# A change to a kernel

A Trainium2 kernel in Tile. Each change is traced through the code before it is run; then its result is given, and at the end why.

## The inputs

From the reference program:

~~~python
kernel_name = 'mk_conv_preact_d4_conv_nchw64_d9e0af'
~~~

The reference program's inputs, by name, type and shape:

~~~text
x: float32 [16, 64, 128, 128]
L0_conv_conv_w: float32 [64, 64]
L2_conv_W: float32 [64, 64, 3, 3]
L2_conv_b: float32 [64]
L3_conv_w_bin: float32 [64, 64, 3, 3]
L3_conv_w1x1: float32 [64, 64, 1, 1]
L3_conv_b1x1: float32 [64]
L3_conv_gamma: float32 [64]
L3_conv_beta: float32 [64]
~~~

## The kernel

This version passes the check below.

~~~python
from contextlib import ExitStack
import numpy as np
import concourse.bass as bass
import concourse.tile as tile
from concourse import mybir
from concourse._compat import with_exitstack
F32 = mybir.dt.float32
AF = mybir.ActivationFunctionType
ALU = mybir.AluOpType
AX = mybir.AxisListType
B, C, H, W = 16, 64, 128, 128
P = 128
HW = H * W
HH = H // 2
NP = H // 2
R = 8
NS = HH // R
EARLY = 3
CP = 4
GN_EPS = 1e-5
BN_EPS = 1e-5
TO_SLOTS = [(0, 0, 1, 0), (0, 1, 0, 0), (0, 1, 1, 1), (1, 0, 0, 1), (1, 0, 1, 2), (1, 1, 0, 2)]
TO_PAIRS = [(0, 0, 0, 1), (0, 0, 1, 0), (0, 1, 0, 0), (1, 0, 1, 2), (1, 1, 0, 2), (1, 1, 1, 1)]
PLANE = NP * W
def single(table, n):
    for o in range(2):
        planes = [i for m, i, half, _ in table if (m, half) == (n, o)]
        if len(planes) == 1:
            return o, planes[0]
NAMES = [("I", P), ("same", P), ("hsame", P), ("gavg", P), ("gmean", P), ("bnavg", P), ("Id", C), ("q", 1),
         ("keep0", 1), ("keep1", 1), ("lower", 1), ("upper", 1)]
AT = {}
K_END = 0
for _n, _w in NAMES:
    AT[_n] = (K_END, K_END + _w)
    K_END += _w
class InOrder:
    def __init__(self, tc, engine):
        self.tc, self.engine = tc, engine
    def __getattr__(self, name):
        call = getattr(self.engine, name)
        def ordered(*args, **kwargs):
            return self.tc.keep_in_program_order(call(*args, **kwargs))
        return ordered
def constants():
    k = np.zeros((P, K_END), np.float32)
    p = np.arange(P)
    ch = p % C
    def put(name, a):
        k[:, AT[name][0]:AT[name][1]] = a
    same = ch[:, None] == ch[None, :]
    pair = ch[:, None] // 2 == ch[None, :] // 2
    put("I", np.eye(P))
    put("same", same)
    put("hsame", 0.5 * same)
    put("gavg", 0.25 * pair)
    put("gmean", pair / (2.0 * HW))
    put("bnavg", (ch[:, None] == (p // 2)[None, :]) / (B * HW))
    put("Id", ch[:, None] == np.arange(C)[None, :])
    put("q", 0.25)
    put("keep0", (~((ch >= C // 4) & (ch < C // 2)))[:, None])
    put("keep1", (~(ch < C // 4))[:, None])
    put("lower", (p < C)[:, None])
    put("upper", (p >= C)[:, None])
    return k
@with_exitstack
def tile_kernel(ctx: ExitStack, tc: tile.TileContext, x, cw_h, w2_t, b2, wbin_t, w1_t, b1, gamma, beta, consts, out):
    nc = tc.nc
    pe, dve, act, sp, pool = (InOrder(tc, e) for e in (nc.tensor, nc.vector, nc.scalar, nc.sync, nc.gpsimd))
    PSUM = bass.MemoryType.PSUM
    cpool = ctx.enter_context(tc.tile_pool(name="cpool", bufs=1))
    dram = ctx.enter_context(tc.tile_pool(name="dram", bufs=1, space=bass.MemoryType.DRAM))
    small = ctx.enter_context(tc.tile_pool(name="small", bufs=4))
    kc = cpool.tile([P, K_END], F32, name="kc")
    nc.sync.dma_start(kc, consts)
    def k(name):
        return kc[:, AT[name][0]:AT[name][1]]
    def load_const(src, shape, name):
        t = cpool.tile(shape, F32, name=name)
        nc.sync.dma_start(t, src)
        return t
    cwh = load_const(cw_h, [P, C], "cwh")
    b2_sb = load_const(b2, [P, 1], "b2_sb")
    b1_sb = load_const(b1, [P, 1], "b1_sb")
    gamma_sb = load_const(gamma, [P, 1], "gamma_sb")
    beta_sb = load_const(beta, [P, 1], "beta_sb")
    bn_sum = cpool.tile([P, B * NS], F32, name="bn_sum")
    bn_sq = cpool.tile([P, B * NS], F32, name="bn_sq")
    x2_d = [dram.tile([W + 2 * C * PLANE + W], F32, name=f"x2_d{b}") for b in range(B)]
    x3_d = [dram.tile([C * HW], F32, name=f"x3_d{b}") for b in range(B)]
    y_d = [dram.tile([C * HW], F32, name=f"y_d{b}") for b in range(B)]
    def flat(ap):
        return ap.rearrange("p j w -> p (j w)")
    def halves(d, h, r0, n):
        v = d[0:C * HW].rearrange("(c r) -> c r", r=HW)
        return v[:, (h * HH + r0) * W:(h * HH + r0 + n) * W]
    def pairs(d, s):
        return d.rearrange("(c j s w) -> c j s w", j=NP, s=2, w=W)[:, :, s, :]
    def planes(d, shift=0):
        return d[W + shift:W + shift + 2 * C * PLANE].rearrange("(p j w) -> p j w", j=NP, w=W)
    with ExitStack() as ph:
        wpool = ph.enter_context(tc.tile_pool(name="wpool", bufs=1))
        xin = ph.enter_context(tc.tile_pool(name="xin", bufs=2))
        work = ph.enter_context(tc.tile_pool(name="work", bufs=2))
        ring = ph.enter_context(tc.tile_pool(name="ring", bufs=2))
        stp = ph.enter_context(tc.tile_pool(name="stp", bufs=2))
        ps_two = ph.enter_context(tc.tile_pool(name="ps_two", bufs=2, space=PSUM))
        ps_one = ph.enter_context(tc.tile_pool(name="ps_one", bufs=1, space=PSUM))
        ps_po = ph.enter_context(tc.tile_pool(name="ps_po", bufs=1, space=PSUM))
        ps_g = ph.enter_context(tc.tile_pool(name="ps_g", bufs=1, space=PSUM))
        ps_sm = ph.enter_context(tc.tile_pool(name="ps_sm", bufs=1, space=PSUM))
        def sv(name, n=1):
            return small.tile([P, n], F32, tag=name, name=name)
        bank = ps_sm.tile([P, 512], F32, name="bank")
        turn = [0]
        def sm(n, rows=P):
            if n > 8:
                return bank[0:rows, P:P + n]
            turn[0] = (turn[0] + 1) % 16
            return bank[0:rows, 8 * turn[0]:8 * turn[0] + n]
        xw = wpool.tile([P, W // 2, C + 1, 2], F32, name="xw")
        nc.gpsimd.memset(xw[:, :, C, :], 1.0)
        xh = wpool.tile([P, 3, R + 2, W + 2], F32, name="xh")
        nc.gpsimd.memset(xh, 0.0)
        junk = wpool.tile([P, R * W], mybir.dt.bfloat16, name="junk")
        wbd = wpool.tile([P, P], F32, name="wbd")
        nc.gpsimd.memset(wbd, 0.0)
        w2 = wpool.tile([P, 3, 3, P], F32, name="w2")
        w3 = wpool.tile([P, 3, 3, P], F32, name="w3")
        nc.gpsimd.memset(w2, 0.0)
        nc.gpsimd.memset(w3, 0.0)
        for slot, i, o, ky in TO_SLOTS:
            nc.scalar.dma_start(w2[i * C:(i + 1) * C, slot, :, o * C:(o + 1) * C], w2_t[:, ky])
        w0 = wpool.tile([P, P], F32, name="w0")
        nc.gpsimd.memset(w0, 0.0)
        wb = work.tile([P, R + 1, W + 2], F32, tag="u", name="wb")
        wb = flat(wb)[0:C, 0:9 * C].rearrange("p (y x c) -> p y x c", y=3, x=3)
        w1 = work.tile([P, R, W + 2], F32, tag="e", name="w1", bufs=1)[0:C, 0, 0:C]
        nc.scalar.dma_start(wb, wbin_t)
        nc.scalar.dma_start(w1, w1_t)
        for ky in range(3):
            pw = sm(3 * C, rows=C).rearrange("p (k c) -> p k c", k=3)
            for kx in range(3):
                nc.tensor.matmul(pw[:, kx, :], wb[:, ky, kx, :], w1, start=True, stop=True)
            for slot, i, o, kk in TO_PAIRS:
                if kk == ky:
                    nc.vector.tensor_copy(w3[i * C:(i + 1) * C, slot, :, o * C:(o + 1) * C], pw)
        packed = {}
        for name, w, table in (("pk2", w2, TO_SLOTS), ("pk3", w3, TO_PAIRS)):
            nc.vector.tensor_add(w[:, 2], w[:, 0], w[:, 1])
            packed[name] = wpool.tile([P, 2, C], F32, name=name)
            for n in range(2):
                o, i = single(table, n)
                for kx, half in ((1, i), (0, 1 - i)):
                    nc.vector.tensor_copy(
                        packed[name][half * C:(half + 1) * C, n], w[i * C:(i + 1) * C, n, kx, o * C:(o + 1) * C]
                    )
        diffs, twins = {}, {}
        for name in ("d2", "d3"):
            diffs[name] = wpool.tile([P, 2, CP, W + 2], F32, name=name)
            nc.gpsimd.memset(diffs[name], 0.0)
            twins[name] = wpool.tile([P, 2, CP, W + 2], F32, name=f"q{name}")
            nc.gpsimd.memset(twins[name], 0.0)
        chains = []
        def tick():
            for c in list(chains):
                if next(c, chains) is chains:
                    chains.remove(c)
        def rstd(mE, eps):
            me = sv("me", 2)
            dve.tensor_copy(me, mE)
            nv = sv("nv")
            dve.scalar_tensor_tensor(nv, me[:, 0:1], me[:, 0:1], me[:, 1:2], op0=ALU.mult, op1=ALU.subtract)
            var = sv("var")
            dve.tensor_scalar(var, nv, -1.0, eps, op0=ALU.mult, op1=ALU.add)
            yield
            sd = sv("sd")
            act.activation(sd, var, AF.Sqrt)
            yield
            r0 = sv("r0")
            dve.reciprocal(r0, sd)
            e = sv("e")
            dve.scalar_tensor_tensor(e, var, r0, r0, op0=ALU.mult, op1=ALU.mult)
            dve.tensor_scalar(e, e, -0.5, 1.5, op0=ALU.mult, op1=ALU.add)
            r = sv("r")
            dve.tensor_mul(r, r0, e)
            return r, me[:, 0:1]
        def coefficients(st, avg, put):
            s2 = sv("s2", 2)
            dve.tensor_reduce(s2, st, axis=AX.X, op=ALU.add)
            pm = sm(2)
            pe.matmul(pm, k(avg), s2, start=True, stop=True)
            yield
            r, mean = yield from rstd(pm, GN_EPS)
            co = sv("co", 2)
            dve.tensor_copy(co[:, 0:1], r)
            dve.scalar_tensor_tensor(co[:, 1:2], mean, -1.0, r, op0=ALU.mult, op1=ALU.mult)
            put(co)
        lead = {}
        def gram_chain(b, pg):
            gs = stp.tile([P, C + 1], F32, tag="gs", name=f"gs_{b}", bufs=1)
            dve.tensor_copy(gs, pg)
            gd = sm(C + 1)
            pe.matmul(gd, k("same"), gs, start=True, stop=True)
            yield
            g = stp.tile([P, C + 1], F32, tag="g", name=f"g_{b}", bufs=1)
            dve.tensor_scalar_mul(g, gd, 1.0 / HW)
            mu = g[:, C:C + 1]
            st = sv("st0", 2)
            dve.tensor_copy(st[:, 0:1], mu)
            junk0 = stp.tile([P, C], F32, tag="junk0", name=f"junk0_{b}", bufs=1)
            dve.scalar_tensor_tensor(
                junk0, g[:, 0:C], 1.0, k("Id"), op0=ALU.mult, op1=ALU.mult, accum_out=st[:, 1:2]
            )
            pm = sm(2)
            pe.matmul(pm, k("gavg"), st, start=True, stop=True)
            yield
            r, mean = yield from rstd(pm, GN_EPS)
            vv = sv("vv", 5)
            dve.tensor_scalar_mul(vv[:, 0:1], mu, -1.0)
            dve.tensor_sub(vv[:, 1:2], mu, mean)
            dve.tensor_copy(vv[:, 2:3], mu)
            dve.tensor_sub(vv[:, 3:4], mu, mean)
            dve.tensor_scalar_mul(vv[:, 4:5], mean, -1.0)
            pr = sm(2 * P, rows=2)
            pe.matmul(pr[:, 0:P], vv[:, 0:2], k("hsame"), start=True, stop=True)
            pe.matmul(pr[:, P:2 * P], vv[:, 2:4], k("hsame"), start=True, stop=True)
            yield
            rw = stp.tile([2, 2 * P], F32, tag="rw", name=f"rw_{b}", bufs=1)
            dve.tensor_copy(rw, pr)
            yield
            pc = sm(C)
            pe.matmul(pc, rw[:, 0:P], rw[:, P:P + C], start=True, stop=True)
            yield
            cs = stp.tile([P, 2, C], F32, tag="cs", name=f"cs_{b}", bufs=1)
            for s in range(2):
                dve.tensor_add(cs[:, s, :], pc, g[:, 0:C])
            rc = stp.tile([P, C], F32, tag="rc", name=f"rc_{b}", bufs=1)
            dve.tensor_scalar(rc, cwh, r, 0.5, op0=ALU.mult, op1=ALU.mult)
            csf = cs.rearrange("p s c -> p (s c)")
            pq = sm(C)
            pe.matmul(pq, csf, rc, start=True, stop=True)
            yield
            r2 = sv("r2")
            dve.tensor_mul(r2, r, r)
            for s in range(2):
                rows = slice(s * C, (s + 1) * C)
                dve.tensor_scalar_mul(wbd[rows, rows], pq[rows], r2[rows])
            ad = stp.tile([P, C], F32, tag="ad", name=f"ad_{b}", bufs=1)
            dve.scalar_tensor_tensor(ad, pq, r2, k("Id"), op0=ALU.mult, op1=ALU.add)
            abd = stp.tile([P, P], F32, tag="abd", name=f"abd_{b}", bufs=EARLY + 3)
            dve.tensor_add(abd, wbd, k("I"))
            yield
            pd = sm(C + 3)
            pe.matmul(pd[:, 0:C], csf, ad, start=True, stop=True)
            pe.matmul(pd[:, C:C + 2], abd, vv[:, 2:4], start=True, stop=True)
            pe.matmul(pd[:, C + 2:C + 3], wbd, vv[:, 4:5], start=True, stop=True)
            yield
            pp = stp.tile([P, 2, C], F32, tag="pp", name=f"pp_{b}", bufs=1)
            for s in range(2):
                dve.tensor_mul(pp[:, s, :], pd[:, 0:C], ad)
            av = sv("av", 3)
            dve.tensor_copy(av, pd[:, C:C + 3])
            pk = sm(1)
            pe.matmul(pk, pp.rearrange("p s c -> p (s c)"), k("q"), start=True, stop=True)
            yield
            bias = sv("bias")
            dve.tensor_copy(bias, av[:, 2:3])
            st1 = sv("st1", 2)
            dve.tensor_add(st1[:, 0:1], av[:, 0:1], bias)
            t = sv("t1")
            dve.scalar_tensor_tensor(t, av[:, 1:2], av[:, 1:2], pk, op0=ALU.mult, op1=ALU.subtract)
            dve.scalar_tensor_tensor(
                st1[:, 1:2], st1[:, 0:1], st1[:, 0:1], t, op0=ALU.mult, op1=ALU.subtract
            )
            pm = sm(2)
            pe.matmul(pm, k("gavg"), st1, start=True, stop=True)
            yield
            r, mean = yield from rstd(pm, GN_EPS)
            co = stp.tile([P, 4], F32, tag="co1", name=f"co1_{b}", bufs=EARLY + 3)
            dve.tensor_copy(co[:, 0:1], r)
            dve.tensor_sub(co[:, 1:2], bias, mean)
            dve.tensor_mul(co[:, 1:2], co[:, 1:2], r)
            dve.reciprocal(co[:, 2:3], r)
            dve.tensor_copy(co[:, 3:4], mean)
            lead[b] = abd, co
        class Gram:
            first, last = 0, NS + 1
            def __init__(self, b):
                self.b, self.xr, self.w = b, {}, 0
            def at(self, i, q):
                b = self.b
                CG = C // 8
                if i < NS:
                    if q == 0 and i != 1:
                        for m in range(i + (1 if i == 2 else 2) if i else 0, min(i + 3, NS)):
                            t = xin.tile([P, CG, W], F32, tag="xr", name=f"xr_{b}_{m}", bufs=3)
                            sp.dma_start(t, x[b].rearrange("c h w -> h c w")[:, m * CG:(m + 1) * CG, :])
                            self.xr[m] = t
                    if q == 3 and i > 0:
                        for m in (0, 1) if i == 1 else (i,):
                            act.copy(
                                xw[:, :, m * CG:(m + 1) * CG, :].rearrange("p w c t -> p c w t"),
                                self.xr.pop(m).rearrange("p c (w t) -> p c w t", t=2),
                            )
                    return
                n = 4 * (i - NS) + q
                if n == 0:
                    self.pg = ps_g.tile([P, CP, W], F32, tag="g", name=f"pg_{b}")[:, 0, 0:C + 1]
                for _ in range(22 if n < 4 else 20 if n < 6 else 0):
                    w = self.w
                    s = w % 2
                    pe.matmul(
                        self.pg[s * C:(s + 1) * C, :], xw[:, w // 2, 0:C, s], xw[:, w // 2, :, s],
                        start=(w < 2), stop=(w >= W - 2),
                    )
                    self.w += 1
                if n == 6:
                    chains.append(gram_chain(b, self.pg))
        lo, hi = slice(0, C), slice(C, P)
        def cols(o):
            return slice(o * C, (o + 1) * C)
        coefs2, coefs3 = {}, {}
        class Front:
            first, last = -3, NS
            def __init__(self, b):
                self.b, self.xs, self.po, self.x2 = b, {}, {}, {}
                self.st = stp.tile([P, 2, NS], F32, tag="st2", name=f"st2_{b}")
            def chunk(self, i):
                return xh[:, (self.b * NS + i) % 3]
            def normalized(self, dst, src, rows=slice(0, P)):
                act.activation(dst, src, AF.Identity, bias=self.co[rows, 1:2], scale=self.co[rows, 0:1])
            def load(self, i):
                b = self.b
                t = xin.tile([P, R, W], F32, tag="x", name=f"x_{b}_{i}")
                for h in range(2):
                    sp.dma_start(flat(t[h * C:(h + 1) * C]), halves(x[b].rearrange("c h w -> (c h w)"), h, i * R, R))
                self.xs[i] = t
            def mix(self, i, g):
                po = ps_po.tile([P, CP, W], F32, tag="po", name=f"po_{self.b}_{i}_{g}")
                for o in (0, 1) if g == 0 else (1, 0):
                    pe.matmul(
                        po[cols(o)], self.abd[:, cols(o)], self.xs[i][:, g * CP:(g + 1) * CP, :], start=True, stop=True
                    )
                self.po[i, g] = po
            def prepare(self, i, g):
                po = self.po[i, g]
                self.normalized(self.chunk(i)[:, 1 + g * CP:1 + (g + 1) * CP, 1:1 + W], po)
                if g == 0 and i > 0:
                    self.normalized(self.chunk(i - 1)[:, R + 1, 1:1 + W], po[:, 0, :])
                if g == 1 and i + 1 < NS:
                    self.normalized(self.chunk(i + 1)[:, 0, 1:1 + W], po[:, CP - 1, :])
            def at(self, i, q):
                b = self.b
                if q == 0:
                    if i == -3:
                        self.xe = xin.tile([P, W], F32, tag="xe", name=f"xe_{b}", bufs=1)
                        sp.dma_start(self.xe[lo], x[b][:, HH, :])
                        sp.dma_start(self.xe[hi], x[b][:, HH - 1, :])
                        sp.dma_start(x2_d[b][0:W].rearrange("(p w) -> p w", p=1), w0[0:1, 0:W])
                    if i + 3 < NS:
                        self.load(i + 3)
                    if -1 <= i < NS - 1:
                        self.prepare(i + 1, 1)
                    if 1 <= i:
                        self.store(i - 1)
                        act.activation(
                            junk.rearrange("p (j w) -> p j w", w=W), self.x2.pop(i - 1), AF.Square,
                            accum_out=self.st[:, 1, i - 1:i],
                        )
                    if i == NS:
                        chains.append(coefficients(self.st, "gmean", lambda co: coefs2.update({b: co})))
                if q == 1 and -2 <= i < NS - 2:
                    if i == -2:
                        self.abd, self.co = lead.pop(b)
                        self.pe = ps_g.tile([P, CP, W], F32, tag="g", name=f"pe_{b}")[:, 0, :]
                        pe.matmul(self.pe, self.abd, self.xe, start=True, stop=True)
                    self.mix(i + 2, 0)
                if q == 2:
                    if i == -2:
                        nc.gpsimd.memset(self.chunk(0)[lo, 0, :], 0.0)
                        self.normalized(self.chunk(0)[hi, 0, 1:1 + W], self.pe[hi], hi)
                        self.pel = small.tile([P, W], F32, tag="pel", name=f"pel_{b}", bufs=1)
                        self.normalized(self.pel[lo], self.pe[lo], lo)
                    if i == NS - 2:
                        nc.gpsimd.memset(self.chunk(NS - 1)[hi, R + 1, :], 0.0)
                        act.copy(self.chunk(NS - 1)[lo, R + 1, 1:1 + W], self.pel[lo])
                if 0 <= i < NS:
                    self.sobel(i, q)
                if q == 2 and -2 <= i < NS - 2:
                    self.prepare(i + 2, 0)
                if q == 3 and -2 <= i < NS - 2:
                    self.mix(i + 2, 1)
                    self.xs.pop(i + 2)
            def sobel(self, i, q):
                b = self.b
                v = self.chunk(i)
                if q == 0:
                    self.u = work.tile([P, R + 1, W + 2], F32, tag="u", name=f"u_{b}_{i}")
                    self.e = work.tile([P, R, W + 2], F32, tag="e", name=f"e_{b}_{i}", bufs=1)
                    dve.scalar_tensor_tensor(
                        self.u, v[:, 1:R + 2, :], 3.0, v[:, 0:R + 1, :], op0=ALU.mult, op1=ALU.add
                    )
                    dve.tensor_sub(self.e, v[:, 2:R + 2, :], v[:, 0:R, :])
                h, p = self.u[:, 0:R, :], self.e[:, :, 0:W + 1]
                gx, gy = h[:, :, 0:W], p[:, :, 0:W]
                if q == 1:
                    dve.scalar_tensor_tensor(h, h, 3.0, self.u[:, 1:R + 1, :], op0=ALU.mult, op1=ALU.add)
                    dve.scalar_tensor_tensor(p, self.e[:, :, 1:W + 2], 3.0, p, op0=ALU.mult, op1=ALU.add)
                    dve.tensor_sub(gx, h[:, :, 2:W + 2], gx)
                if q == 2:
                    act.activation(gx, gx, AF.Abs)
                    dve.scalar_tensor_tensor(gy, gy, 3.0, p[:, :, 1:W + 1], op0=ALU.mult, op1=ALU.add)
                if q == 3:
                    act.activation(gy, gy, AF.Abs)
                    x2 = gx
                    dve.scalar_tensor_tensor(
                        x2, v[:, 1:1 + R, 1:1 + W], self.co[:, 2:3], gx, op0=ALU.mult, op1=ALU.add
                    )
                    dve.scalar_tensor_tensor(
                        x2, gy, self.co[:, 3:4], x2, op0=ALU.add, op1=ALU.add, accum_out=self.st[:, 0, i:i + 1]
                    )
                    self.x2[i] = x2
            def store(self, i):
                d = planes(x2_d[self.b]).rearrange("(c s) j w -> c s j w", s=2)
                for h in range(2):
                    for s in range(2):
                        j0 = (h * HH + i * R) // 2
                        sp.dma_start(
                            d[:, s, j0:j0 + R // 2, :],
                            self.x2[i][h * C:(h + 1) * C].rearrange("p (j s) w -> p s j w", s=2)[:, s],
                        )
        def by_parity(t):
            v = t[:, 0:R, :].rearrange("p (j s) w -> p s j w", s=2)
            return v[:, 0], v[:, 1]
        def difference(d, t, n=R):
            even, odd = by_parity(t)
            after = t[:, 1:R + 1, :].rearrange("p (j s) w -> p s j w", s=2)[:, 1]
            m = n // 2
            dve.tensor_sub(d[:, 0, 0:m, 1:1 + W], even[:, 0:m], odd[:, 0:m])
            dve.tensor_sub(d[:, 1, 0:m, 1:1 + W], after[:, 0:m], odd[:, 0:m])
        def taps(o, p, wts, srcs, pad=0):
            made = []
            for kx in (1, 0, 2):
                o0, o1 = (0, W) if kx == 1 else (1, W) if kx == 0 else (0, W - 1)
                for wt, src in zip(wts, srcs):
                    made.append((
                        p[cols(o), :, o0:o1], wt[:, kx, cols(o)], src[:, :, o0 + kx - 1 + pad:o1 + kx - 1 + pad]
                    ))
            return made
        def issue(halves, first=0):
            n = [0, 0]
            o = first
            while n[0] < len(halves[0]) or n[1] < len(halves[1]):
                if n[o] < len(halves[o]):
                    dst, wt, src = halves[o][n[o]]
                    n[o] += 1
                    pe.matmul(dst, wt, src, start=(n[o] == 1), stop=(n[o] == len(halves[o])))
                o = 1 - o
        def products(p, wts, srcs):
            issue([taps(o, p, wts, srcs) for o in range(2)])
        def shared(p, wt, t, m=CP):
            products(p[:, 0:m], [wt[:, 2]], [by_parity(t)[1][:, 0:m]])
        def own(p, n, table, wt, name, m=CP):
            d, q, pk = diffs[name][:, n, 0:m], twins[name][:, n, 0:m], packed[f"pk{name[1]}"][:, n]
            o, _ = single(table, n)
            some = [None, None]
            some[1 - o] = taps(1 - o, p[:, 0:m], [wt[:, n]], [d], 1)
            some[o] = [
                (p[cols(o), 0:m], pk, q[:, :, 1:1 + W]),
                (p[cols(o), 0:m, 0:W - 1], wt[:, n, 2, cols(o)], d[:, :, 2:1 + W]),
            ]
            issue(some, 1 - o)
        tiles3 = {}
        class Layer2:
            first, last = -2, NS
            def __init__(self, b):
                self.b, self.v, self.res, self.p = b, {}, {}, {}
                self.st = stp.tile([P, 2, NS], F32, tag="st3", name=f"st3_{b}")
                tiles3[b] = []
            def load(self, i):
                b = self.b
                t = ring.tile([P, R + 1, W], F32, tag="v2", name=f"v2_{b}_{i}", bufs=3)
                parts = [(i * R, 0, R + 1)] if i + 1 < NS else [(i * R, 0, R), (0, R, 1)]
                for c0, c1, shift in ((0, C // 4, 1), (C // 4, C // 2, -1), (C // 2, C, 0)):
                    src = planes(x2_d[b], shift).rearrange("(c s) j w -> s c j w", s=2)
                    for j, at, n in parts:
                        for s in range(2):
                            sp.dma_start(flat(t[s * C + c0:s * C + c1, at:at + n]), flat(src[s, c0:c1, j:j + n, :]))
                self.v[i] = t
            def load_residual(self, i):
                b = self.b
                t = ring.tile([P, R, W], F32, tag="xr2", name=f"xr2_{b}_{i}")
                src = planes(x2_d[b]).rearrange("(c s) j w -> c s j w", s=2)
                sp.dma_start(flat(t[hi]), flat(src[:, 1, i * R:(i + 1) * R, :]))
                parts = [(i * R + 1, 0, R)] if i + 1 < NS else [(i * R + 1, 0, R - 1), (0, R - 1, 1)]
                for j, at, n in parts:
                    sp.dma_start(flat(t[lo, at:at + n]), flat(src[:, 0, j:j + n, :]))
                self.res[i] = t
            def store(self, i):
                d, t = x3_d[self.b], tiles3[self.b][i]
                for s in range(2):
                    v = pairs(d, 1)[:, i * R:(i + 1) * R, :].rearrange("c (n s) w -> c s n w", s=2)
                    sp.dma_start(v[:, s], t[hi, s])
                for s in range(2):
                    j = i * R + 1 + s
                    m = CP if i + 1 < NS or s == 0 else CP - 1
                    if j + 2 * m <= NP:
                        v = pairs(d, 0)[:, j:j + 2 * m, :].rearrange("c (n s) w -> c s n w", s=2)[:, 0]
                    else:
                        v = pairs(d, 0)[:, j - 1:j - 1 + 2 * m, :].rearrange("c (n s) w -> c s n w", s=2)[:, 1]
                    sp.dma_start(v, t[lo, s, 0:m])
                if i + 1 == NS:
                    sp.dma_start(pairs(d, 0)[:, 0:1, :], t[lo, 1, CP - 1:CP])
            def twin(self):
                d, q = diffs["d2"], twins["d2"]
                for n in range(2):
                    _, i = single(TO_SLOTS, n)
                    pool.dma_start(flat(q[cols(i), n]), flat(d[cols(i), n]))
                    pool.dma_start(
                        flat(q[cols(1 - i), n])[:, 1:CP * (W + 2)], flat(d[cols(i), n])[:, 0:CP * (W + 2) - 1]
                    )
            def at(self, i, q):
                b = self.b
                closing = i + 1 == NS
                m = CP - 1 if closing else CP
                if q == 0:
                    if i + 2 < NS:
                        self.load(i + 2)
                    if 1 <= i:
                        x3 = tiles3[b][i - 1]
                        two = self.p.pop(i - 1)[0]
                        dve.scalar_tensor_tensor(
                            x3.rearrange("p s j w -> p (s j w)"), two.rearrange("p s j w -> p (s j w)"), 1.0,
                            x3.rearrange("p s j w -> p (s j w)"), op0=ALU.mult, op1=ALU.add,
                            accum_out=self.st[:, 0, i - 1:i],
                        )
                    if 0 <= i < NS:
                        difference(diffs["d2"], self.v[i], R if i + 1 < NS else R - 2)
                        self.twin()
                if q == 1:
                    if -1 <= i < NS - 1:
                        self.load_residual(i + 1)
                    if 1 <= i:
                        act.activation(
                            junk, tiles3[b][i - 1].rearrange("p s j w -> p (s j w)"), AF.Square,
                            accum_out=self.st[:, 1, i - 1:i],
                        )
                    if i == NS:
                        chains.append(coefficients(self.st, "gmean", lambda co: coefs3.update({b: co})))
                if q == 2:
                    if -1 <= i < NS - 1:
                        if i == -1:
                            self.co = coefs2.pop(b)
                        t = self.v[i + 1]
                        act.activation(t, t, AF.Identity, bias=self.co[:, 1:2], scale=self.co[:, 0:1])
                        act.mul(t[:, :, 0:1], t[:, :, 0:1], k("keep0"))
                        act.mul(t[:, :, W - 1:W], t[:, :, W - 1:W], k("keep1"))
                    if 0 <= i < NS:
                        t = self.v[i]
                        one = ps_one.tile([P, CP, W], F32, tag="one", name=f"one2_{b}_{i}")
                        two = ps_two.tile([P, 2, CP, W], F32, tag="two", name=f"two2_{b}_{i}")
                        self.p[i] = two, one
                        shared(one, w2, t, m)
                        if closing:
                            pe.matmul(one[:, m, :], w0, t[:, R, :], start=True, stop=True)
                        own(two[:, 0], 0, TO_SLOTS, w2, "d2", m)
                        if closing:
                            products(
                                two[:, 0, m:CP], [w2[:, 0], w2[:, 1]], [t[:, R - 2:R - 1, :], t[:, R - 1:R, :]]
                            )
                    if 1 <= i:
                        self.store(i - 1)
                if q == 3:
                    if 0 <= i < NS:
                        t = self.v.pop(i)
                        two, one = self.p[i]
                        own(two[:, 1], 1, TO_SLOTS, w2, "d2", m)
                        if closing:
                            p = two[:, 1, m:CP]
                            issue([taps(0, p, [w2[:, 1]], [t[:, R:R + 1, :]]), taps(1, p, [w2[:, 0]], [t[:, R - 1:R, :]])])
                        x3 = ring.tile([P, 2, CP, W], F32, tag="x3", name=f"x3_{b}_{i}", bufs=NS + 2)
                        tiles3[b].append(x3)
                        for s, res in enumerate(by_parity(self.res.pop(i))):
                            dve.scalar_tensor_tensor(x3[:, s], one, b2_sb, res, op0=ALU.add, op1=ALU.add)
        class Layer3:
            first, last = -1, NS
            def __init__(self, b):
                self.b, self.v, self.p, self.y = b, {}, {}, {}
            def prepare(self, i):
                b, tiles = self.b, tiles3[self.b]
                t = ring.tile([P, R + 1, W], F32, tag="v3", name=f"v3_{b}_{i}")
                self.v[i] = t
                def norm(dst, src, co):
                    act.activation(dst, src, AF.Identity, bias=co[:, 1:2], scale=co[:, 0:1])
                if i == 0:
                    self.co = coefs3.pop(b)
                    self.edge = {}
                    for half in ("lower", "upper"):
                        self.edge[half] = sv(f"edge_{half}", 2)
                        dve.tensor_scalar_mul(self.edge[half], self.co, k(half))
                    norm(t[:, 0, :], tiles[NS - 1][:, 1, CP - 1, :], self.edge["lower"])
                else:
                    norm(t[:, 0, :], tiles[i - 1][:, 1, CP - 1, :], self.co)
                v = t[:, 1:R + 1, :].rearrange("p (n s) w -> p s n w", s=2)
                norm(v[:, 0], tiles[i][:, 0], self.co)
                m = CP if i + 1 < NS else CP - 1
                norm(v[:, 1, 0:m], tiles[i][:, 1, 0:m], self.co)
                if m < CP:
                    norm(t[:, R, :], tiles[i][:, 1, m, :], self.edge["upper"])
            def twin(self):
                d, q = diffs["d3"], twins["d3"]
                for n in range(2):
                    _, i = single(TO_PAIRS, n)
                    act.copy(q[cols(i), n, :, 1:1 + W], d[cols(i), n, :, 1:1 + W])
                    act.copy(q[cols(1 - i), n, :, 2:2 + W], d[cols(i), n, :, 1:1 + W])
            def at(self, i, q):
                b = self.b
                n = b * NS + i
                if q == 0 and 0 <= i < NS:
                    t = self.v[i]
                    one = ps_one.tile([P, CP, W], F32, tag="one", name=f"one3_{b}_{i}")
                    two = ps_two.tile([P, 2, CP, W], F32, tag="two", name=f"two3_{b}_{i}")
                    self.p[i] = two, one
                    shared(one, w3, t)
                    own(two[:, 0], 0, TO_PAIRS, w3, "d3")
                if q == 1:
                    if 0 <= i < NS:
                        two, one = self.p[i]
                        own(two[:, 1], 1, TO_PAIRS, w3, "d3")
                        self.v.pop(i)
                        self.c = ring.tile([P, CP * W], F32, tag="c3", name=f"c3_{b}_{i}", bufs=1)
                        act.activation(self.c, flat(one), AF.Identity, bias=b1_sb)
                    if i + 1 < NS:
                        self.prepare(i + 1)
                    if 1 <= i:
                        y = self.y.pop(i - 1)
                        for s in range(2):
                            for z in range(2):
                                v = pairs(y_d[b], s)[:, (i - 1) * R:i * R, :].rearrange("c (n z) w -> c z n w", z=2)
                                sp.dma_start(v[:, z], y[s * C:(s + 1) * C, z])
                if q == 2:
                    if 0 <= i < NS:
                        y = ring.tile([P, 2, CP, W], F32, tag="y", name=f"y_{b}_{i}")
                        self.y[i] = y
                        two = self.p.pop(i)[0].rearrange("p s j w -> p s (j w)")
                        dve.scalar_tensor_tensor(
                            y.rearrange("p s j w -> p s (j w)"), two, 1.0,
                            self.c.unsqueeze(1).to_broadcast([P, 2, CP * W]),
                            op0=ALU.mult, op1=ALU.add, accum_out=bn_sum[:, n:n + 1],
                        )
                    if i + 1 < NS:
                        difference(diffs["d3"], self.v[i + 1])
                if q == 3:
                    if i + 1 < NS:
                        self.twin()
                    if 0 <= i < NS:
                        act.activation(
                            junk, self.y[i].rearrange("p s j w -> p (s j w)"), AF.Square,
                            accum_out=bn_sq[:, n:n + 1],
                        )
        starts = ((Layer3, 36), (Layer2, 26), (Front, 15))
        live = {}
        def run(stage, b, i, q):
            if 0 <= b < B and stage.first <= i <= stage.last:
                if (stage, b) not in live:
                    live[stage, b] = stage(b)
                live[stage, b].at(i, q)
        pace = {}
        at = 0
        for b in range(B):
            half = 1 <= b <= 2 * EARLY
            pace[b] = at, 2 if half else 1
            at += NS // 2 if half else NS if b else NS + 2
        for step in range(8 * (B - 1) + 36 + NS + 1):
            for q in range(4):
                for stage, at in starts:
                    for b in range(B):
                        run(stage, b, step - at - NS * b, q)
                for b in range(B):
                    at, n = pace[b]
                    for m in range(n):
                        v = 4 * n * (step - at) + n * q + m
                        run(Gram, b, v // 4, v % 4)
                tick()
        while chains:
            tick()
    ps_sm = ctx.enter_context(tc.tile_pool(name="ps_bn", bufs=1, space=PSUM))
    mv = cpool.tile([P, 2], F32, name="mv")
    dve.tensor_reduce(mv[:, 0:1], bn_sum, axis=AX.X, op=ALU.add)
    dve.tensor_reduce(mv[:, 1:2], bn_sq, axis=AX.X, op=ALU.add)
    pm = ps_sm.tile([P, 2], F32, name="pm_bn")
    pe.matmul(pm, k("bnavg"), mv, start=True, stop=True)
    me = cpool.tile([P, 2], F32, name="me_bn")
    dve.tensor_copy(me, pm)
    var = cpool.tile([P, 1], F32, name="var_bn")
    dve.scalar_tensor_tensor(var, me[:, 0:1], me[:, 0:1], me[:, 1:2], op0=ALU.mult, op1=ALU.subtract)
    dve.tensor_scalar(var, var, -1.0, BN_EPS, op0=ALU.mult, op1=ALU.add)
    sd = cpool.tile([P, 1], F32, name="sd_bn")
    act.activation(sd, var, AF.Sqrt)
    r0 = cpool.tile([P, 1], F32, name="r0_bn")
    dve.reciprocal(r0, sd)
    e = cpool.tile([P, 1], F32, name="e_bn")
    dve.scalar_tensor_tensor(e, var, r0, r0, op0=ALU.mult, op1=ALU.mult)
    dve.tensor_scalar(e, e, -0.5, 1.5, op0=ALU.mult, op1=ALU.add)
    sc = cpool.tile([P, 1], F32, name="sc")
    dve.tensor_mul(sc, r0, e)
    dve.tensor_mul(sc, sc, gamma_sb)
    sh = cpool.tile([P, 1], F32, name="sh")
    dve.tensor_mul(sh, me[:, 0:1], sc)
    dve.tensor_sub(sh, beta_sb, sh)
    io = ctx.enter_context(tc.tile_pool(name="io", bufs=6))
    N = 16 * W
    NQ = HH * W // N
    parts = [(b, q) for b in range(B) for q in range(NQ)]
    loaded = {}
    def whole(d, q):
        return d.rearrange("(p n) -> p n", p=P)[:, q * N:(q + 1) * N]
    def fetch(n):
        if n < len(parts):
            b, q = parts[n]
            yt = io.tile([P, N], F32, tag="yt", name=f"yt_{b}_{q}")
            sp.dma_start(yt, whole(y_d[b], q))
            rt = io.tile([P, N], F32, tag="rt", name=f"rt_{b}_{q}")
            sp.dma_start(rt, whole(x3_d[b], q))
            loaded[n] = yt, rt
    for n in range(4):
        fetch(n)
    for n, (b, q) in enumerate(parts):
        fetch(n + 4)
        yt, rt = loaded.pop(n)
        act.activation(yt, yt, AF.Relu, bias=sh, scale=sc)
        dve.scalar_tensor_tensor(rt, yt, 255.0, rt, op0=ALU.min, op1=ALU.add)
        sp.dma_start(whole(out[b].rearrange("c h w -> (c h w)"), q), rt)
def kernel(x, L0_conv_conv_w, L2_conv_W, L2_conv_b, L3_conv_w_bin, L3_conv_w1x1, L3_conv_b1x1, L3_conv_gamma,
           L3_conv_beta):
    import concourse.bacc as bacc
    from concourse.bass_utils import run_bass_kernel_spmd
    def laid(a):
        return np.ascontiguousarray(a)
    def both(a):
        return laid(np.tile(np.asarray(a).reshape(C, -1), (2, 1)))
    def twice(a):
        return laid(np.repeat(np.asarray(a).reshape(C, -1), 2, axis=0))
    given = {
        "x": laid(x),
        "cw_h": both(np.asarray(L0_conv_conv_w).T),
        "w2_t": laid(np.asarray(L2_conv_W).transpose(1, 2, 3, 0)),
        "b2": both(L2_conv_b),
        "wbin_t": laid(np.asarray(L3_conv_w_bin).transpose(0, 2, 3, 1)),
        "w1_t": laid(np.asarray(L3_conv_w1x1).reshape(C, C).T),
        "b1": both(L3_conv_b1x1),
        "gamma": twice(L3_conv_gamma),
        "beta": twice(L3_conv_beta),
        "consts": constants(),
    }
    nc = bacc.Bacc("TRN2", target_bir_lowering=False, num_devices=1)
    args = {
        n: nc.dram_tensor(f"in_{n}", a.shape, mybir.dt.from_np(a.dtype), kind="ExternalInput").ap()
        for n, a in given.items()
    }
    out = nc.dram_tensor("out_0", (B, C, H, W), F32, kind="ExternalOutput").ap()
    with tile.TileContext(nc) as tc:
        tile_kernel(tc, **args, out=out)
    res = run_bass_kernel_spmd(nc, [{f"in_{n}": a for n, a in given.items()}], core_ids=[0])
    return res.results[0]["out_0"]
~~~

## The check

Each version is built for the chip and then run in the instruction-level simulator with its race detector on. The run must end, and the outputs must be finite and agree with the reference within bounds. A version can fail by a data race, a semaphore race, a deadlock, NaN or inf, wrong values, a read of memory that it has not written, or a refusal by the build. The simulator fills memory that was never written with NaN and refuses most reads of bytes that still belong to an earlier tile. Tile gives a tile its slot at its first write; tiles of one tag take their slots in the order in which the code first writes them, while other ready work may be reordered; a deadlock over slots is found when the kernel is built.

## Change 1, to the kernel above

~~~diff
--- before.py
+++ after.py
@@ -111,6 +111,13 @@
         ps_sm = ph.enter_context(tc.tile_pool(name="ps_sm", bufs=1, space=PSUM))
         def sv(name, n=1):
             return small.tile([P, n], F32, tag=name, name=name)
+        def cols(o):
+            return slice(o * C, (o + 1) * C)
+        last = [1]
+        def small_product(dst, wt, src):
+            for o in (1 - last[0], last[0]):
+                pe.matmul(dst[cols(o)], wt[:, cols(o)], src, start=True, stop=True)
+            last[0] = o
         bank = ps_sm.tile([P, 512], F32, name="bank")
         turn = [0]
         def sm(n, rows=P):
@@ -173,7 +180,6 @@
             dve.scalar_tensor_tensor(nv, me[:, 0:1], me[:, 0:1], me[:, 1:2], op0=ALU.mult, op1=ALU.subtract)
             var = sv("var")
             dve.tensor_scalar(var, nv, -1.0, eps, op0=ALU.mult, op1=ALU.add)
-            yield
             sd = sv("sd")
             act.activation(sd, var, AF.Sqrt)
             yield
@@ -185,11 +191,12 @@
             r = sv("r")
             dve.tensor_mul(r, r0, e)
             return r, me[:, 0:1]
-        def coefficients(st, avg, put):
+        def coefficients(st, put):
             s2 = sv("s2", 2)
             dve.tensor_reduce(s2, st, axis=AX.X, op=ALU.add)
+            yield
             pm = sm(2)
-            pe.matmul(pm, k(avg), s2, start=True, stop=True)
+            small_product(pm, k("gmean"), s2)
             yield
             r, mean = yield from rstd(pm, GN_EPS)
             co = sv("co", 2)
@@ -200,8 +207,10 @@
         def gram_chain(b, pg):
             gs = stp.tile([P, C + 1], F32, tag="gs", name=f"gs_{b}", bufs=1)
             dve.tensor_copy(gs, pg)
+            if b > 1:
+                yield
             gd = sm(C + 1)
-            pe.matmul(gd, k("same"), gs, start=True, stop=True)
+            small_product(gd, k("same"), gs)
             yield
             g = stp.tile([P, C + 1], F32, tag="g", name=f"g_{b}", bufs=1)
             dve.tensor_scalar_mul(g, gd, 1.0 / HW)
@@ -212,8 +221,10 @@
             dve.scalar_tensor_tensor(
                 junk0, g[:, 0:C], 1.0, k("Id"), op0=ALU.mult, op1=ALU.mult, accum_out=st[:, 1:2]
             )
+            if b > 1:
+                yield
             pm = sm(2)
-            pe.matmul(pm, k("gavg"), st, start=True, stop=True)
+            small_product(pm, k("gavg"), st)
             yield
             r, mean = yield from rstd(pm, GN_EPS)
             vv = sv("vv", 5)
@@ -222,13 +233,16 @@
             dve.tensor_copy(vv[:, 2:3], mu)
             dve.tensor_sub(vv[:, 3:4], mu, mean)
             dve.tensor_scalar_mul(vv[:, 4:5], mean, -1.0)
+            if b > 1:
+                yield
             pr = sm(2 * P, rows=2)
             pe.matmul(pr[:, 0:P], vv[:, 0:2], k("hsame"), start=True, stop=True)
             pe.matmul(pr[:, P:2 * P], vv[:, 2:4], k("hsame"), start=True, stop=True)
             yield
             rw = stp.tile([2, 2 * P], F32, tag="rw", name=f"rw_{b}", bufs=1)
             dve.tensor_copy(rw, pr)
-            yield
+            if b > 1:
+                yield
             pc = sm(C)
             pe.matmul(pc, rw[:, 0:P], rw[:, P:P + C], start=True, stop=True)
             yield
@@ -238,8 +252,10 @@
             rc = stp.tile([P, C], F32, tag="rc", name=f"rc_{b}", bufs=1)
             dve.tensor_scalar(rc, cwh, r, 0.5, op0=ALU.mult, op1=ALU.mult)
             csf = cs.rearrange("p s c -> p (s c)")
+            if b > 1:
+                yield
             pq = sm(C)
-            pe.matmul(pq, csf, rc, start=True, stop=True)
+            small_product(pq, csf, rc)
             yield
             r2 = sv("r2")
             dve.tensor_mul(r2, r, r)
@@ -250,19 +266,22 @@
             dve.scalar_tensor_tensor(ad, pq, r2, k("Id"), op0=ALU.mult, op1=ALU.add)
             abd = stp.tile([P, P], F32, tag="abd", name=f"abd_{b}", bufs=EARLY + 3)
             dve.tensor_add(abd, wbd, k("I"))
-            yield
+            if b > 1:
+                yield
             pd = sm(C + 3)
-            pe.matmul(pd[:, 0:C], csf, ad, start=True, stop=True)
-            pe.matmul(pd[:, C:C + 2], abd, vv[:, 2:4], start=True, stop=True)
-            pe.matmul(pd[:, C + 2:C + 3], wbd, vv[:, 4:5], start=True, stop=True)
+            small_product(pd[:, 0:C], csf, ad)
+            small_product(pd[:, C:C + 2], abd, vv[:, 2:4])
+            small_product(pd[:, C + 2:C + 3], wbd, vv[:, 4:5])
             yield
             pp = stp.tile([P, 2, C], F32, tag="pp", name=f"pp_{b}", bufs=1)
             for s in range(2):
                 dve.tensor_mul(pp[:, s, :], pd[:, 0:C], ad)
             av = sv("av", 3)
             dve.tensor_copy(av, pd[:, C:C + 3])
+            if b > 1:
+                yield
             pk = sm(1)
-            pe.matmul(pk, pp.rearrange("p s c -> p (s c)"), k("q"), start=True, stop=True)
+            small_product(pk, pp.rearrange("p s c -> p (s c)"), k("q"))
             yield
             bias = sv("bias")
             dve.tensor_copy(bias, av[:, 2:3])
@@ -273,8 +292,10 @@
             dve.scalar_tensor_tensor(
                 st1[:, 1:2], st1[:, 0:1], st1[:, 0:1], t, op0=ALU.mult, op1=ALU.subtract
             )
+            if b > 1:
+                yield
             pm = sm(2)
-            pe.matmul(pm, k("gavg"), st1, start=True, stop=True)
+            small_product(pm, k("gavg"), st1)
             yield
             r, mean = yield from rstd(pm, GN_EPS)
             co = stp.tile([P, 4], F32, tag="co1", name=f"co1_{b}", bufs=EARLY + 3)
@@ -314,12 +335,11 @@
                         self.pg[s * C:(s + 1) * C, :], xw[:, w // 2, 0:C, s], xw[:, w // 2, :, s],
                         start=(w < 2), stop=(w >= W - 2),
                     )
+                    last[0] = s
                     self.w += 1
                 if n == 6:
                     chains.append(gram_chain(b, self.pg))
         lo, hi = slice(0, C), slice(C, P)
-        def cols(o):
-            return slice(o * C, (o + 1) * C)
         coefs2, coefs3 = {}, {}
         class Front:
             first, last = -3, NS
@@ -338,10 +358,7 @@
                 self.xs[i] = t
             def mix(self, i, g):
                 po = ps_po.tile([P, CP, W], F32, tag="po", name=f"po_{self.b}_{i}_{g}")
-                for o in (0, 1) if g == 0 else (1, 0):
-                    pe.matmul(
-                        po[cols(o)], self.abd[:, cols(o)], self.xs[i][:, g * CP:(g + 1) * CP, :], start=True, stop=True
-                    )
+                small_product(po, self.abd, self.xs[i][:, g * CP:(g + 1) * CP, :])
                 self.po[i, g] = po
             def prepare(self, i, g):
                 po = self.po[i, g]
@@ -369,12 +386,12 @@
                             accum_out=self.st[:, 1, i - 1:i],
                         )
                     if i == NS:
-                        chains.append(coefficients(self.st, "gmean", lambda co: coefs2.update({b: co})))
+                        chains.append(coefficients(self.st, lambda co: coefs2.update({b: co})))
                 if q == 1 and -2 <= i < NS - 2:
                     if i == -2:
                         self.abd, self.co = lead.pop(b)
                         self.pe = ps_g.tile([P, CP, W], F32, tag="g", name=f"pe_{b}")[:, 0, :]
-                        pe.matmul(self.pe, self.abd, self.xe, start=True, stop=True)
+                        small_product(self.pe, self.abd, self.xe)
                     self.mix(i + 2, 0)
                 if q == 2:
                     if i == -2:
@@ -448,15 +465,16 @@
                         p[cols(o), :, o0:o1], wt[:, kx, cols(o)], src[:, :, o0 + kx - 1 + pad:o1 + kx - 1 + pad]
                     ))
             return made
-        def issue(halves, first=0):
+        def issue(halves):
             n = [0, 0]
-            o = first
             while n[0] < len(halves[0]) or n[1] < len(halves[1]):
-                if n[o] < len(halves[o]):
-                    dst, wt, src = halves[o][n[o]]
-                    n[o] += 1
-                    pe.matmul(dst, wt, src, start=(n[o] == 1), stop=(n[o] == len(halves[o])))
-                o = 1 - o
+                o = 1 - last[0]
+                if n[o] == len(halves[o]):
+                    o = last[0]
+                dst, wt, src = halves[o][n[o]]
+                n[o] += 1
+                pe.matmul(dst, wt, src, start=(n[o] == 1), stop=(n[o] == len(halves[o])))
+                last[0] = o
         def products(p, wts, srcs):
             issue([taps(o, p, wts, srcs) for o in range(2)])
         def shared(p, wt, t, m=CP):
@@ -470,7 +488,7 @@
                 (p[cols(o), 0:m], pk, q[:, :, 1:1 + W]),
                 (p[cols(o), 0:m, 0:W - 1], wt[:, n, 2, cols(o)], d[:, :, 2:1 + W]),
             ]
-            issue(some, 1 - o)
+            issue(some)
         tiles3 = {}
         class Layer2:
             first, last = -2, NS
@@ -525,8 +543,6 @@
                 closing = i + 1 == NS
                 m = CP - 1 if closing else CP
                 if q == 0:
-                    if i + 2 < NS:
-                        self.load(i + 2)
                     if 1 <= i:
                         x3 = tiles3[b][i - 1]
                         two = self.p.pop(i - 1)[0]
@@ -539,6 +555,8 @@
                         difference(diffs["d2"], self.v[i], R if i + 1 < NS else R - 2)
                         self.twin()
                 if q == 1:
+                    if i + 2 < NS:
+                        self.load(i + 2)
                     if -1 <= i < NS - 1:
                         self.load_residual(i + 1)
                     if 1 <= i:
@@ -547,7 +565,7 @@
                             accum_out=self.st[:, 1, i - 1:i],
                         )
                     if i == NS:
-                        chains.append(coefficients(self.st, "gmean", lambda co: coefs3.update({b: co})))
+                        chains.append(coefficients(self.st, lambda co: coefs3.update({b: co})))
                 if q == 2:
                     if -1 <= i < NS - 1:
                         if i == -1:
@@ -563,22 +581,22 @@
                         self.p[i] = two, one
                         shared(one, w2, t, m)
                         if closing:
-                            pe.matmul(one[:, m, :], w0, t[:, R, :], start=True, stop=True)
-                        own(two[:, 0], 0, TO_SLOTS, w2, "d2", m)
+                            small_product(one[:, m, :], w0, t[:, R, :])
+                        own(two[:, 1], 1, TO_SLOTS, w2, "d2", m)
                         if closing:
-                            products(
-                                two[:, 0, m:CP], [w2[:, 0], w2[:, 1]], [t[:, R - 2:R - 1, :], t[:, R - 1:R, :]]
-                            )
+                            p = two[:, 1, m:CP]
+                            issue([taps(0, p, [w2[:, 1]], [t[:, R:R + 1, :]]), taps(1, p, [w2[:, 0]], [t[:, R - 1:R, :]])])
                     if 1 <= i:
                         self.store(i - 1)
                 if q == 3:
                     if 0 <= i < NS:
                         t = self.v.pop(i)
                         two, one = self.p[i]
-                        own(two[:, 1], 1, TO_SLOTS, w2, "d2", m)
+                        own(two[:, 0], 0, TO_SLOTS, w2, "d2", m)
                         if closing:
-                            p = two[:, 1, m:CP]
-                            issue([taps(0, p, [w2[:, 1]], [t[:, R:R + 1, :]]), taps(1, p, [w2[:, 0]], [t[:, R - 1:R, :]])])
+                            products(
+                                two[:, 0, m:CP], [w2[:, 0], w2[:, 1]], [t[:, R - 2:R - 1, :], t[:, R - 1:R, :]]
+                            )
                         x3 = ring.tile([P, 2, CP, W], F32, tag="x3", name=f"x3_{b}_{i}", bufs=NS + 2)
                         tiles3[b].append(x3)
                         for s, res in enumerate(by_parity(self.res.pop(i))):
@@ -659,7 +677,7 @@
                             junk, self.y[i].rearrange("p s j w -> p (s j w)"), AF.Square,
                             accum_out=bn_sq[:, n:n + 1],
                         )
-        starts = ((Layer3, 36), (Layer2, 26), (Front, 15))
+        starts = ((Layer3, 35), (Layer2, 25), (Front, 15))
         live = {}
         def run(stage, b, i, q):
             if 0 <= b < B and stage.first <= i <= stage.last:
@@ -671,8 +689,8 @@
         for b in range(B):
             half = 1 <= b <= 2 * EARLY
             pace[b] = at, 2 if half else 1
-            at += NS // 2 if half else NS if b else NS + 2
-        for step in range(8 * (B - 1) + 36 + NS + 1):
+            at += (NS // 2 if half else NS) + {0: 4, 2 * EARLY: 2}.get(b, 0)
+        for step in range(8 * (B - 1) + 35 + NS + 1):
             for q in range(4):
                 for stage, at in starts:
                     for b in range(B):
~~~

### Trace

**Step 1. Hunks in order.**
- New `cols`, `last = [1]` and `small_product`: one product is split into two 64-column halves in a chosen order.
- `rstd`: the yield before `Sqrt` goes.
- `coefficients`: the `avg` argument goes, a yield is added after the reduce, and the product is split.
- `gram_chain`: split products, new yields for `b > 1`, and two old yields now only for `b > 1`. Touches `bank`, `gs`, `g`, `rw`, `cs`, `wbd`, `abd`.
- `Gram.at`: sets `last[0] = s`. The old `cols` is removed.
- `mix`, `pe`: split through `small_product` (tags `po`, `g`).
- `issue`: the half is chosen by `last`.
- `Layer2`: `load(i + 2)` moves from q 0 to q 1; planes 0 and 1 of `two` swap between q 2 and q 3; the zero product is split.
- `starts` 36/26 become 35/25; `pace` gaps and the step count change.

**Step 2. Names and scope.** Is `last` in `Gram.at` the class attribute `first, last = 0, NS + 1`? A method body does not see class scope, so `last[0] = s` reaches the list in `tile_kernel`. Nothing rebinds it there. `cols` is defined before all its users.

**Step 3. `small_product`.** The tuple `(1 - last[0], last[0])` is built once, so both halves run. Each has `dst[0:64]` or `dst[64:128]`, K = 128, M = 64. Every `wt` passed has 128 columns: the constants, `csf` (2·64), `abd`, `wbd`, `pp` flattened, `w0`. `pr` (2 rows) and `pc` (source of 2 rows) stay ordinary matmuls. All 128 rows are written before `dve` reads them.

**Step 4. PSUM bits.** `start=True` clears bits over the bank and the quadrants written (the Trainium skill, PSUM page). Does a split product break an open group? Products in `bank` are all start and stop, so nothing accumulates there. `one[:, m, :]` is written after `shared` has ended, and only bits clear, not data. `pg` and `po` have their own banks.

**Step 5. `issue`.** With lengths 3 and 2, `o = 1 - last[0]`; if that half is exhausted, `o = last[0]`, and the while condition guarantees it has work left. The first entry of each half covers the full width (`kx == 1`, or `pk` over W), and start falls on `n[o] == 1`. The halves lie in different quadrants, so interleaving is harmless whichever goes first.

**Step 6. Moved load.** Layer2 starts at 25, so i = -2 is step 23+8b. Front's i = 8 is 15+8b+8 = 23+8b, where q 0 issues `store(7)`. Layer2 runs before Front within a quarter; would `load(0)` precede that store? At q 0 it would, but it now sits at q 1, after it. All of `x2_d` is written in the code before the read, and Tile tracks the dependency. The residual load comes at step 24.
Slots of `v2` (3): `load(i+2)` at q 1 of i takes the slot of v[i-1], last read at q 2 of i-1. For the next image, `load(0)` comes at i = 6, q 1, and takes v[5], finished. `v[0]` is normalized at i = -1 q 2, after its load.

**Step 7. Coefficients.** The chain is appended at 23+8b q 0. Ticks: reduce q 0, product q 1, to `Sqrt` q 2, `put` q 3. `coefs2.pop` is at 24+8b q 2. For Layer3: appended 33+8b q 1, put on the tick of 34+8b q 0, popped at 34+8b q 1. That is one quarter of margin and it holds. Still four ticks: one yield removed, one added.

**Step 8. Gram chain length.** For b > 1 the segments are gs, gd, g, pm, sqrt, vv, pr, rw, pc, cs, pq, abd, pd, pp, pk, st1, pm, sqrt, co: 19 ticks. For b ≤ 1 there are 11.
At half pace a chain is appended at v = 38, that is step at+4, q 3, every 16 ticks. Do chains b and b+1 overlap? Yes: segments 17–19 of b run with 1–3 of b+1. The wide region `bank[:, 128:...]` is rewritten by the new `gd` at segment 2; the older chain last reads `pd` there at segment 14. `gs` ends at 2, `g` at 10, `cs` at 13, `pp` at 15, all before the next first write. The 16 narrow slots rotate far more slowly than they are consumed.

**Step 9. Small tags, 4 slots.** Gram's `r` is made at segment 6 and last read at 12. The preceding chain makes its `r` at this chain's tick 3, earlier; coefficient chains start at steps 7 and 1 mod 8, so at most two intervene. `co` of `coefs2` lives from 23+8b q 3 to 31+8b q 2, with one `coefs3` tile between. No fifth allocation precedes a last read.

**Step 10. Pace.** Starts: 0, 12, 16, 20, 24, 28, 32, 38, 46, ..., 102.
- Chain 0: ticks 38 to 48, step 12 q 0; `lead.pop(0)` at 13 q 1.
- Chain 1: 67 to 77, step 19; pop at 21.
- Chain 2: 83 to 101, step 25; pop at 29.
- Chain 3: 99 to 117, end of step 29; pop at 37.
- Chain 15: 446 to 464, step 116; pop at 133.

`abd` has 6 slots: abd 6 is written at step 39, abd 0 last read at 20. For b = 1: 50 against 28. `co1` is last read at 22+8b, also clear.

**Step 11. Shared `g` bank (1 slot).** `pg` is live at steps 8–9, then 16, 20, 24, 28, 32, 36, then 46–47, 54–55 and so on. `pe` lives at 13, 21, 29, 37, 45, 53. A meeting would deadlock; none occurs.
`xw` (one buffer): at half pace image b's matmuls end at step at+4 q 2, and b+1's first copy is v = 7, q 3 of that step. At full pace, 47 q 1 against 47 q 3.

**Step 12. Layer2 and Layer3.** Their offset stays 10, so `one` and `two` alternate as before. `x3` has 10 slots: tile (b+1, j) is written at 33+8b+j q 3; tile (b, j-2) is last read by `prepare(j-1)` at 33+8b+j q 1. The plane swap is safe: both differences and twins are made at q 0, and `t` is popped only at q 3. The closing row goes with its plane each time, and both are complete before the add in the next q 0.

**Step 13. Loop end.** 8·15+35+9 = 164 steps, last index 163; Layer3 of image 15 has i = 8 at 35+120+8 = 163, so its last y store is issued.

**Step 14. Weighing.** No fault was found. The riskiest new access is `load(0)` of `x2_d` at step 23+8b, closed by its place under `if q == 1` after Front's q 0 `self.store(i - 1)`; next is the 19-tick chain overlap, closed by segment counts. The forecast is a pass.

Verdict before the run: it passes the check (chance of passing: 93 in 100).

### Result

The version passed the check. It also gave the right result on a Trainium2 chip.

## Why change 1 passed

A near version produced NaN or inf:

~~~text
NonfiniteError: x2_d0_77 has 16 nan elements, 0.08680555555555555%
~~~

From that version to this one:

~~~diff
--- before.py
+++ after.py
@@ -544,6 +544,4 @@
                 m = CP - 1 if closing else CP
                 if q == 0:
-                    if i + 2 < NS:
-                        self.load(i + 2)
                     if 1 <= i:
                         x3 = tiles3[b][i - 1]
@@ -558,4 +556,6 @@
                         self.twin()
                 if q == 1:
+                    if i + 2 < NS:
+                        self.load(i + 2)
                     if -1 <= i < NS - 1:
                         self.load_residual(i + 1)
~~~

The tight place is `load(0)` of `x2_d`. Channels C/4 to C/2 are read with shift -1, so for j = 0, w = 0 the source is the last element of the preceding plane, j = 63. `store(7)` writes that element: with h = 1, `j0` is (64 + 56) // 2 = 60, so it covers j 60 to 63.

`starts` now has Layer2 at 25, so its i = -2 falls on step 23 + 8b, the step of Front's i = 8, where `self.store(i - 1)` stands under q == 0. Layer2 is run before Front within a quarter. `load(i + 2)` under `if q == 1` therefore follows the store in program order, and Tile's tracking supplies the wait.

The near version loads at q 0. One DMA of that channel group has 16 × 9 × 128 = 18432 elements; 16 of them are 0.0868 %, the count and share in the message for `x2_d0_77`. These are very likely the 16 unwritten plane ends, one per channel. `act.mul` by `keep0` would zero a finite value there, but not NaN.

The kernel before the change, with Layer2 at 26, loaded at step 24 q 0, after the store. The rule, write before read in program order, comes from the code and the message. The near version on a chip: not run.

The trace in hindsight. Step 6 decided it: it asked whether `load(0)` precedes `store(7)`, and closed that with the q 1 place. It did not show which bytes need the last store; only the shift -1 read makes `store(7)` matter, since the unshifted rows j 0 to 8 come from stores 0 to 2. Its phrase "All of `x2_d` is written" is too wide: the last W elements of each `x2_d` tile are never written, which is harmless because no load reaches them (the shift 1 read covers only channels below C/4).

Step 10 has one slip: "Chain 3: 99 to 117, end of step 29". Tick 117 is step 29, q 1; the pop at step 37 is unaffected. The other counts hold on recount: 19 and 11 ticks, 164 steps, slots of `v2`, `x3` and `abd`.

The pass settles the shared `g` bank and the one-quarter margin of `coefs3`. No step rested on left-out lines.

To carry over. When a pipeline stage that reads a DRAM scratch buffer starts earlier, find the latest store that any shifted read touches, including the one element before a plane, and check that the store is issued first within the same step and quarter.
